# A change to a kernel

A Trainium2 kernel in raw Bass. Each change is traced through the code before it is run; then its result is given, and at the end why.

## The inputs

From the reference program:

~~~python
kernel_name = 'mk_gnn_preln_d1_gnn_r8_a946c1'
~~~

The reference program's inputs, by name, type and shape:

~~~text
x: float32 [12500, 256]
src: int32 [212500]
dst: int32 [212500]
L0_gnn_g0: float32 [256]
L0_gnn_b0: float32 [256]
L0_gnn_W1a: float32 [256, 256]
L0_gnn_b1a: float32 [256]
L0_gnn_g1: float32 [256]
L0_gnn_bt1: float32 [256]
L0_gnn_W1b: float32 [256, 256]
L0_gnn_b1b: float32 [256]
L0_gnn_W2a: float32 [256, 256]
L0_gnn_b2a: float32 [256]
L0_gnn_g2: float32 [256]
L0_gnn_bt2: float32 [256]
L0_gnn_W2b: float32 [256, 256]
L0_gnn_b2b: float32 [256]
~~~

## The kernel

This version passes the check below. Parts that the changes do not touch are left out, as marked.

~~~python
import math
from contextlib import ExitStack
from itertools import islice
import concourse.bass as bass
from concourse import mybir
P = 128
N = 12500
D = 256
E = 212500
KC = D // P
LN_EPS = 1e-5
BN_EPS = 1e-5
NB = (N + P - 1) // P
NPAD = NB * P
LAST = N - (NB - 1) * P
CH = 7
NCH = NB // CH
LB = NCH // 2
NPAIR = NB // 2
PB = 4
DP = 260
PITCH = NB + 2
NPOS = P * PITCH
STRIDES = (4, 5)
TABLE = (1 + len(STRIDES)) * NPOS + 8
LR = 1932
NR = (E + LR - 1) // LR
TAIL = E - (NR - 1) * LR
SORT = 2048
GIVEN = 16 * P
RAW = GIVEN // P
ROWS_OF = [4, 4, 3, 2, 2, 2, 1, 1, 1]
T = len(ROWS_OF)
NT = T * NR
PAIRED = {0: (2, 3), 1: (2, 3), 2: (1, 2), 4: (0, 1), 5: (0, 1), 3: (1,)}
CODED = list(PAIRED)
HOT_AT = {0: 0, 1: 2, 2: 4, 4: 6, 5: 8, 3: 10}
FIRST_AT = {0: 11, 1: 12, 2: 13, 3: 14, 6: 15, 7: 16, 8: 17}
UNITS = 18
PRODUCTS = [([(0, FIRST_AT[t])] if t in FIRST_AT else []) + [(d, HOT_AT[t] + i) for i, d in enumerate(PAIRED.get(t, ()))]
            for t in range(T)]
LAST_PAIRED = max(CODED) + 1
SINGLE = 7
PAIR = 5
SLOT_OVER = [(2 * P, -2.0 ** (32 * 6 - 127)), (3 * P, -2.0 ** (32 * 3 - 127)), (LAST_PAIRED * P, 2.0 ** (32 * 6 - 127))]
SLOT_UNDER = [(2 * P - 1, -2.0 ** (32 * 3 - 127)), (4 * P - 1, 0.0)]
UP = 512
PAD_SRC = 1000 * P + P - 1
SRC_CAP = 13500
REMOVED = float(2 ** 22)
DROPPED = float(2 ** 126)
WHOLE = 1.5 * 2 ** 23
LN_VAR_AT = (12, 47)
LN_REST_AT = (20, 50)
NODES_PER_ROW = LR * N / E
NODE_TOL = 60
LEAST = [g * NODES_PER_ROW - NODE_TOL for g in range(NR)]
BLOCK_END = [max(g for g in range(NR) if LEAST[g] < P * (b + 1)) for b in range(NB)]
BLOCKS_AFTER = [[b for b in range(NB) if BLOCK_END[b] == g] for g in range(NR)]
BLOCKS_REACHED = [min(NB, int(LEAST[g] + 2 * NODE_TOL) // P + 2) for g in range(NR)]
TWICE = 18
ONLY_PAIRS = range(LAST_PAIRED)
ONLY_SINGLES = range(LAST_PAIRED, T)
STORED_FIRST = 3
COPIES_BESIDE = 5
def tiles_of(layer, g):
    return ONLY_PAIRS if layer and g < TWICE else range(T)
TILES = ([(0, g, t) for g in range(NR) for t in range(T)]
         + [(1, g, t) for g in range(TWICE) for t in ONLY_SINGLES]
         + [(1, g, t) for g in range(NR) for t in tiles_of(1, g)])
NUMBER = {tile: k for k, tile in enumerate(TILES)}
def visit(layer, g):
    return layer * (NR + TWICE) + g
def tiles_up_to(layer, g):
    return NUMBER[layer, g, tiles_of(layer, g)[-1]] + 1
RING = 38
LANDINGS = 24
TILE_AT, TILE_BEFORE = [], []
def place_tiles():
    at, holder = 0, [None] * RING
    for k, (_, _, t) in enumerate(TILES):
        n = ROWS_OF[t]
        if at + n > RING:
            at = 0
        TILE_AT.append(at)
        TILE_BEFORE.append(max([h for h in holder[at:at + n] if h is not None] + [k - LANDINGS] * (k >= LANDINGS), default=None))
        holder[at:at + n] = [k] * n
        at += n
place_tiles()
BN_EARLY = max(b for b in range(NB) if BLOCK_END[b - 1] + 4 <= NR - 4)
LAST_PIECES = [(0, 3), (3, 5), (5, 6), (6, 7)]
AT_ONCE = 4
TAKES = NR * RAW // AT_ONCE
QUARTER = 64
assert TWICE % 2 == 0 and BLOCKS_REACHED[TWICE - 1] <= STORED_FIRST * CH and LAST_PAIRED == min(set(range(T)) - set(CODED))
assert NB % (2 * CH) == 0 and TAIL < LR and NR < P and RAW % AT_ONCE == 0
assert all(max(b for b in TILE_BEFORE[:k + 1] if b is not None) >= k - LANDINGS for k in range(LANDINGS, 2 * NT))
assert BLOCK_END[0] >= 1 and len(BLOCKS_AFTER[NR - 1]) == 2 and max(len(x) for x in BLOCKS_AFTER[:NR - 1]) == 1
assert NB * (QUARTER + 1) <= RING * DP and 4 * SORT <= RING * DP and 2 * CH * D <= RING * DP
F32 = mybir.dt.float32
I32 = mybir.dt.int32
I16 = mybir.dt.int16
ALU = mybir.AluOpType
ACT = mybir.ActivationFunctionType
def build(nc, x, src, dst, g0, b0, W1a, b1a, g1, bt1, W1b, b1b, W2a, b2a, g2, bt2, W2b, b2b, out):
    tables = [nc.dram_tensor(f"node_rows_{i}", (TABLE, DP), F32, kind="Internal").ap() for i in range(2)]
    layers = [(W1a, b1a, g1, bt1, W1b, b1b), (W2a, b2a, g2, bt2, W2b, b2b)]
    ctx = ExitStack()
    with ctx:
        def sb(name, shape, dt=F32):
            return ctx.enter_context(nc.sbuf_tensor(name, shape, dt))
        def pb(name, shape):
            return ctx.enter_context(nc.psum_tensor(name, shape, F32))
        def sem(name):
            return ctx.enter_context(nc.semaphore(name))
        acc = sb("acc", [P, (NB + 1) * DP])
        rows = sb("rows", [P, RING * DP])
# ... lines 118 to 124 left out
        work = sb("work", [P, 3 * SORT])
# ... lines 126 to 130 left out
        hots = [work[:, i * UNITS * P:(i + 1) * UNITS * P] for i in range(2)]
        act_major = work[:, 0:CH * D].rearrange("p (u k f) -> p u k f", k=KC, f=P)
        pre_relu = work[:, CH * D:(CH + 2) * D].rearrange("p (u f) -> p u f", f=D)
        gen_diag = work[:, 0:AT_ONCE * P]
        gen_hot = work[:, AT_ONCE * P:2 * AT_ONCE * P]
        gen_rows = work[:, 2 * AT_ONCE * P:2 * AT_ONCE * P + AT_ONCE * (QUARTER + 1)].rearrange(
            "p (j f) -> p j f", f=QUARTER + 1)
# ... lines 138 to 147 left out
        ident = sb("ident", [P, P])
# ... lines 149 to 170 left out
        is_general = sb("is_general", [1, 1], I32)
# ... lines 172 to 191 left out
        agg_ps = [pb(f"agg_ps{i}", [P, 512]) for i in range(2)]
        tr_ps = [pb(f"tr_ps{i}", [P, 512]) for i in range(2)]
# ... lines 194 to 203 left out
        setup_done = sem("setup_done")
# ... lines 205 to 230 left out
        tile_landed = [sem(f"tile_landed{i}") for i in range(LANDINGS)]
        hot_begun = sem("hot_begun")
        onehot_ready = sem("onehot_ready")
        tiles_done = sem("tiles_done")
        walks_done = sem("walks_done")
        sums_added = sem("sums_added")
# ... lines 237 to 243 left out
        gen_turns = sem("gen_turns")
        transposed = sem("transposed")
        pair_measured = sem("pair_measured")
        sum_transposed = sem("sum_transposed")
        sum_taken = sem("sum_taken")
        z_done = sem("z_done")
        z_kept = sem("z_kept")
# ... lines 251 to 261 left out
        def block_of(b):
            return acc[:, bass.ds(b * DP, D)]
        def half_block(b, k):
            return acc[:, bass.ds(b * DP + k * P, P)]
        def chunk_of(c):
            return acc[:, c * (CH * DP):(c + 1) * (CH * DP)].rearrange("p (k f) -> p k f", f=DP)[:, :, 0:D]
        def dram_chunk(dram, c):
            return dram[c * (CH * P):(c + 1) * (CH * P), :].rearrange("(k p) f -> p k f", p=P)
        def short_chunk(dram, sbuf):
            first = (NCH - 1) * CH * P
            cut = first + (CH - 1) * P
            return ((dram[first:cut, :].rearrange("(k p) f -> p k f", p=P), sbuf[:, 0:CH - 1, :]),
                    (dram[cut:N, :], sbuf[0:LAST, CH - 1, :]))
        def x_slot(i):
            return rows[:, i * CH * D:(i + 1) * CH * D].rearrange("p (k f) -> p k f", f=D)
        def at(table, i):
            return table[0:1, bass.ds(i, 1)]
        def tile_rows(k, first, width):
            at_row = (TILE_AT[k] + first) * DP
            return rows[:, at_row:at_row + width]
        def landed(k):
            return 16 * (k // LANDINGS + 1)
        def last_landed(layer, i):
            return landed(max(k for k in range((layer + 1) * NT) if k % LANDINGS == i))
        def by_tile(of, tiles):
            return of[:, :].rearrange("p (g j) -> p j g", j=tiles)
        def bank_tiles(bank):
            return bank[:, :].rearrange("p (j g) -> p j g", g=P)[:, :, 0:NR]
        def places(table, b0, b1):
            return table[0:NPOS, :].rearrange("(p b) f -> p b f", b=PITCH)[:, b0:b1, :]
        def block_rows(b0, b1, step=1):
            return acc[:, :].rearrange("p (b f) -> p b f", f=DP)[:, b0:b1:step, :]
        def strided_places(table, b0, b1):
            for i, stride in enumerate(STRIDES):
                copy = table[(i + 1) * NPOS:(i + 2) * NPOS, :].rearrange("(r p j) f -> r p j f", r=stride, j=PITCH // stride)
                for r in range(stride):
                    first = b0 + (r - b0) % stride
                    n = len(range(first, b1, stride))
                    if n:
                        yield copy[r, :, first // stride:first // stride + n, :], block_rows(first, b1, stride)
        def spare_places(table):
            for b in range(NB, PITCH):
                yield places(table, b, b + 1), block_rows(NB, NB + 1)
                for i, stride in enumerate(STRIDES):
                    copy = table[(i + 1) * NPOS:(i + 2) * NPOS, :].rearrange("(r p j) f -> r p j f", r=stride, j=PITCH // stride)
                    yield copy[b % stride, :, b // stride:b // stride + 1, :], block_rows(NB, NB + 1)
            yield table[TABLE - 8:TABLE, :], acc[0:8, NB * DP:(NB + 1) * DP]
        EDGE_PIECES = ((0, 64), (64, NR - 1 - 64), (NR - 1, 1))
        EDGE_DMAS = 2 * len(EDGE_PIECES)
        CONST_DMAS = 6 + 8
        SPARE = sum(1 for _ in spare_places(tables[0]))
        COPY_DMAS = [sum(1 for _ in strided_places(tables[0], c * CH, (c + 1) * CH)) for c in range(NCH)]
        FIRST_DMAS = [16 * i * (STORED_FIRST + sum(COPY_DMAS[:STORED_FIRST])) for i in (1, 2)]
        TABLE_DMAS = [16 * (NCH - STORED_FIRST + 2 * SPARE), 16 * (2 * (NCH - STORED_FIRST) - 1 + len(LAST_PIECES) + 2 * SPARE)]
        COPIES_DMAS = [16 * i * sum(COPY_DMAS[STORED_FIRST:]) for i in (1, 2)]
        BN = 4
        POOL_LOADED = 5
        POOL_SETUP = 8
        SETUP_PLACES = 8
        SETUP_LANES = 23
        SRC_LIST = [(agg_ps[0], 0, 0, 4), (agg_ps[1], 0, 4, 8), (tr_ps[0], 0, 8, T)]
        LANE_LIST = [(tr_ps[0], 1, 8, T), (tr_ps[1], 0, 0, 4), (mm_ps[0], 0, 4, 8)]
        CODE_PLACES = [(set_ps, 0), (set_ps, 1), (set_ps, 2), (set_ps, 3), (mm_ps[1], 0), (mm_ps[1], 1)]
        def edge_rows(of, at, step, n, width):
            return bass.AP(of.tensor, of.offset + at, [[step, n], [1, width]])
        block = ctx.enter_context(nc.Block())
        @block.sync
        def _(sp):
# ... lines 330 to 349 left out
            def store_rows(t, c, done, count):
                sp.wait_ge(done, count)
                b0, b1 = c * CH, (c + 1) * CH
                sp.dma_start(places(tables[t], b0, b1), block_rows(b0, b1)
                             ).then_inc(first_stored if c < STORED_FIRST else table_stored, 16)
            def copies_of(t):
                for c in range(NCH):
                    for to, of in strided_places(tables[t], c * CH, (c + 1) * CH):
                        yield to, of, first_stored if c < STORED_FIRST else copies_stored
            def store_last_rows():
                for at_block, end in LAST_PIECES:
                    b0, b1 = (NCH - 1) * CH + at_block, (NCH - 1) * CH + end
                    sp.wait_ge(y_out, b1)
                    sp.dma_start(places(tables[1], b0, b1), block_rows(b0, b1)).then_inc(table_stored, 16)
            def store_last(dram, sbuf, stored, first):
                for at_block, end in LAST_PIECES:
                    sp.wait_ge(y_out, first + (NCH - 1) * CH + end)
                    rows_of = dram[((NCH - 1) * CH + at_block) * P:min(dram.shape[0], ((NCH - 1) * CH + end) * P), :]
                    if rows_of.shape[0] % P:
                        to, of = rows_of, sbuf[0:LAST, at_block, :]
                    else:
                        to, of = rows_of.rearrange("(k p) f -> p k f", p=P), sbuf[:, at_block:end, :]
                    sp.dma_start(to, of).then_inc(stored, 16)
# ... lines 373 to 381 left out
            for i, v in enumerate((g0, b0, b1a, g1, bt1, b2a, g2, bt2)):
                sp.dma_start(vec[:, i, :], v.rearrange("(k p) -> p k", p=P),
                             allow_slow_non_contiguous=True).then_inc(consts_loaded, 16)
            copies = copies_of(1)
            for c in range(NCH - 1):
# ... lines 387 to 393 left out
            def load_again(c):
                sp.dma_start(x_slot(c % 2), dram_chunk(x, c)).then_inc(x_again[c % 2], 16)
# ... lines 396 to 408 left out
        def _(pool):
# ... lines 410 to 418 left out
            pool.memset(ones[:, :], 1.0)
            pool.memset(acc[:, :].rearrange("p (b f) -> p b f", f=DP)[:, :, D:DP], 1.0).then_inc(pool_consts, 1)
            done = 0
            def setup(ins):
                nonlocal done
                ins.then_inc(pool_setup, 1)
                done += 1
# ... lines 426 to 441 left out
            def gather(layer, g, t):
                nonlocal freed
                k = NUMBER[layer, g, t]
                before = TILE_BEFORE[k]
                if before is not None and before + 1 > freed:
                    freed = before + 1
                    pool.wait_ge(tiles_done, freed)
                pool.indirect_dma_start(
                    tile_rows(k, 0, ROWS_OF[t] * DP), None, tables[layer][0:NPOS if layer and g < TWICE and t >= LAST_PAIRED else TABLE, :],
                    bass.IndirectOffsetOnAxis(src_all[:, g * T + t:g * T + t + 1], 0)
                ).then_inc(tile_landed[k % LANDINGS], 16)
            for layer in range(2):
                pool.wait_ge(first_stored, FIRST_DMAS[layer])
                pool.wait_ge(table_stored, TABLE_DMAS[layer])
# ... lines 456 to 463 left out
            for i in range(LANDINGS):
                pool.wait_ge(tile_landed[i], last_landed(1, i))
        @block.tensor
        def _(pe):
            pe.sem_inc(y_done, CH)
            pe.sem_inc(sum_transposed, 2)
            pe.wait_ge(setup_done, SETUP_PLACES)
            for of, banks in ((src_rows, raw_ps[0:4]), (dst_rows, raw_ps[4:8])):
                for j in range(RAW):
                    mm = pe.transpose(banks[j // 4][:, (j % 4) * P:(j % 4 + 1) * P], of[:, j * P:(j + 1) * P], ident[:, :])
            mm.then_inc(raw_transposed, 1)
            pe.wait_ge(raw_taken, 1)
            pe.wait_ge(setup_done, SETUP_LANES)
            pe.matmul(agg_ps[0][:, 0:P], ones[:, :], lanes_diag[:, :], start=True, stop=True)
            pe.matmul(agg_ps[0][0:1, P:2 * P], first_block[:, 0:1], ident[:, :], start=True, stop=True
                      ).then_inc(setup_products, 1)
            for b in range(NB):
                pe.wait_ge(h_ready, b // CH + 1)
                for k, bank in enumerate((set_ps, agg_ps[1])):
                    mm = pe.matmul(bank[:, 0:1], half_block(b, k), ones[:, 0:1], start=(b == 0), stop=(b == NB - 1))
            mm.then_inc(bn_summed, 1)
            for q in range(NPAIR):
                if q >= PB:
                    pe.wait_ge(pair_measured, q - PB + 1)
                for u in range(2):
                    for k in range(KC):
                        at_col = (k * 2 + u) * P
                        mm = pe.transpose(pair_ps[q % PB][:, at_col:at_col + P], half_block(2 * q + u, k), ident[:, :])
                mm.then_inc(transposed, 1)
            pe.wait_ge(checks_ready, 1)
            pe.matmul(lane_ps[:, 3 * P:3 * P + 12], ones[:, :], checks[:, :], start=True, stop=True).then_inc(setup_products, 1)
            pe.wait_ge(words_ready, 1)
            pe.wait_ge(pair_measured, NPAIR)
# ... lines 497 to 501 left out
            for t, (bank, place) in zip(CODED, CODE_PLACES):
                mm = pe.transpose(bank[:, place * P:(place + 1) * P], temps[2][:, t * P:(t + 1) * P], ident[:, :])
            mm.then_inc(lists_transposed, 1)
            def shift_product():
                pe.wait_ge(consts_loaded, 16 * CONST_DMAS)
                pe.wait_ge(bn_step, BN)
                for k in range(KC):
                    mm = pe.matmul(set_ps[0:1, 0:D], bn_shift[:, k:k + 1], w_a[0][:, k, :], start=(k == 0), stop=(k == KC - 1))
                mm.then_inc(setup_products, 1)
            def walk(layer):
                width = D + 1 if layer == 0 else D
                def sum_tile(layer, g, t, bank, hot, start, stop):
                    k = NUMBER[layer, g, t]
                    pe.wait_ge(tile_landed[k % LANDINGS], landed(k))
                    for n, (row, unit) in enumerate(PRODUCTS[t]):
                        mm = pe.matmul(bank[:, 0:width], hot[:, unit * P:(unit + 1) * P], tile_rows(k, row, width),
                                       start=(start and n == 0), stop=(stop and n == len(PRODUCTS[t]) - 1))
                    mm.then_inc(tiles_done, 1)
                def sum_row(g, beside=()):
                    pe.wait_ge(onehot_ready, visit(layer, g) + 1)
                    for t in tiles_of(layer, g):
                        if t in beside:
                            beside[t]()
                        sum_tile(layer, g, t, agg_ps[g % 2], hots[g % 2], t == 0, t == tiles_of(layer, g)[-1])
                def sum_singles(g):
                    pe.wait_ge(onehot_ready, visit(layer, g - TWICE) + 1)
                    for t in ONLY_SINGLES:
                        sum_tile(layer, g, t, agg_ps[g % 2], hots[g % 2], t == LAST_PAIRED, t == T - 1)
                def transpose_sum(b, par):
                    pe.wait_ge(sum_taken, b + (layer * NB + 1))
                    for k in range(KC):
                        mm = pe.transpose(tr_ps[par][:, k * P:(k + 1) * P], half_block(b, k), ident[:, :])
                    if layer == 0:
                        mm = pe.matmul(tr_ps[par][0:1, D:D + P], acc[:, b * DP + D:b * DP + D + 1], ident[:, :],
                                       start=True, stop=True)
                    mm.then_inc(sum_transposed, 1)
                def first_product(b, par):
                    pe.wait_ge(sum_taken, b + (layer * NB + 3))
                    pe.wait_ge(z_kept, b + (layer * NB + 1))
                    if layer == 0:
                        pe.wait_ge(setup_done, SETUP_LANES + 1)
                    for o in range(KC):
                        to, last = mm_ps[par][:, o * P:(o + 1) * P], o == KC - 1
                        for k in range(KC):
                            mm = pe.matmul(to, w_a[layer][:, k, o * P:(o + 1) * P], sum_major[:, par, k, :],
                                           start=(o == 0 and k == 0), stop=(last and k == KC - 1 and layer == 1),
                                           skip_group_check=True)
                        if layer == 0:
                            mm = pe.matmul(to, shift_row[0:1, o * P:(o + 1) * P], degree_row[0:1, par, :], start=False,
                                           stop=last, skip_group_check=True)
                    mm.then_inc(z_done, 1)
                def sum_complete(b):
                    pe.wait_ge(sums_added, 2 * (visit(layer, BLOCK_END[b]) + 1))
                with pe.If(pe.value_load(is_general[0:1, 0:1], min_val=0, max_val=1) == 0):
                    def complete(b):
                        sum_complete(b)
                        transpose_sum(b, b % 2)
                    def first_products(g):
                        for b in BLOCKS_AFTER[g]:
                            first_product(b, b % 2)
                    def completes(g):
                        for b in BLOCKS_AFTER[g]:
                            complete(b)
                    if layer:
                        for g in range(TWICE):
                            sum_singles(g)
                    for g in range(NR):
                        if g < NR - 1:
                            sum_row(g)
                        else:
                            sum_row(g, {1: lambda: completes(NR - 2), 2: lambda: first_products(NR - 3),
                                        4: lambda: first_products(NR - 2)})
                        if layer == 0 and g == 1:
                            shift_product()
                        if 2 <= g < NR - 1:
                            first_products(g - 2)
                        if 1 <= g < NR - 1:
                            completes(g - 1)
                    completes(NR - 1)
                    first_products(NR - 1)
                with pe.If(pe.value_load(is_general[0:1, 0:1], min_val=0, max_val=1) == 1):
# ... lines 583 to 586 left out
                    for q in range(D // QUARTER):
                        wide = QUARTER + (layer == 0 and q == D // QUARTER - 1)
                        first_take = (layer * (D // QUARTER) + q) * TAKES
                        with pe.Fori(0, TAKES) as take:
# ... lines 591 to 593 left out
                            with pe.Fori(0, NB) as i:
                                pe.wait_ge(gen_hot_ready, take * (2 * NB) + i + (first_take * 2 * NB + 1))
                                for j in range(AT_ONCE):
                                    mm = pe.matmul(agg_ps[0][:, j * (QUARTER + 1):j * (QUARTER + 1) + wide],
                                                   gen_hot[:, j * P:(j + 1) * P], acc[:, bass.ds(i * DP + q * QUARTER, wide)],
                                                   start=True, stop=True)
                                mm.then_inc(gen_done, 1)
                            pe.wait_ge(gen_added, take * (2 * NB) + (first_take * 2 * NB + NB))
                            pe.sem_inc(gen_turns, 1)
                            with pe.Fori(0, NB) as i:
                                pe.wait_ge(gen_hot_ready, take * (2 * NB) + i + (first_take * 2 * NB + NB + 1))
                                for j in range(AT_ONCE):
                                    mm = pe.matmul(agg_ps[0][:, 0:wide], gen_hot[:, j * P:(j + 1) * P], gen_rows[:, j, 0:wide],
                                                   start=(j == 0), stop=(j == AT_ONCE - 1))
                                mm.then_inc(gen_done, 1)
                    pe.wait_ge(gen_summed, (layer + 1) * (D // QUARTER))
                    pe.sem_inc(tiles_done, 1)
                    for b in range(NB):
                        transpose_sum(b, b % 2)
                        first_product(b, b % 2)
            def second_product(layer):
                for b in range(NB):
                    m = layer * NB + b
                    pe.wait_ge(act_ready, m + 1)
                    pe.wait_ge(y_biased, m + 1)
                    for k in range(KC):
                        mm = pe.matmul(mm_ps[b % 2][:, 0:D], act_major[:, b % CH, k, :], w_b[layer][:, k, :],
                                       start=(k == 0), stop=(k == KC - 1))
                    mm.then_inc(y_done, 1)
            pe.wait_ge(walk_ready, 1)
            for layer in range(2):
# ... lines 625 to 627 left out
        def _(act):
            act.sem_inc(z_kept, 2)
            act.sem_inc(sum_taken, 2)
            def ln_sums(i, k):
                act.wait_ge(x_loaded[k], i * (32 if k == LB - 1 else 16) + 16)
                act.wait_ge(ln_squared, i * LB + max(k - 1, 0))
                first = (i * LB + k) * CH
                for b in range(first, first + CH):
                    ins = act.activation(unread[b % CH], block_of(b), ACT.Copy, accum_out=ln_sum[:, b:b + 1])
                ins.then_inc(ln_summed, 1)
                act.wait_ge(ln_summed, i * LB + k + 1)
                act.activation(ln_less[:, first:first + CH], ln_sum[:, first:first + CH], ACT.Copy, scale=-1.0 / D
                               ).then_inc(ln_centred, 1)
            def ln_squares(i, k):
                act.wait_ge(ln_centred, i * LB + k + 1)
                act.wait_ge(ln_squared, i * LB + k)
                first = (i * LB + k) * CH
                for b in range(first, first + CH):
                    ins = act.activation(unread[b % CH], block_of(b), ACT.Square, bias=ln_less[:, b:b + 1],
                                         accum_out=ln_square[:, b:b + 1])
                ins.then_inc(ln_squared, 1)
            def ln_root_of(i):
                half = slice(i * LB * CH, (i + 1) * LB * CH)
                act.wait_ge(ln_measured, i + 1)
                act.activation(ln_root[:, half], ln_var[:, half], ACT.Sqrt).then_inc(ln_rooted, 1)
            def normalize(i):
                act.wait_ge(ln_ready, i + 1)
                for k in range(LB):
                    for u in range(CH):
                        b = (i * LB + k) * CH + u
                        ins = act.activation(block_of(b), block_of(b), ACT.Relu,
                                             bias=ln_bias[:, b:b + 1], scale=ln_scale[:, b:b + 1])
                    ins.then_inc(h_ready, 1)
            def ln_stats_of(i, k0, k1):
                for k in range(k0, k1):
                    if k < LB:
                        ln_sums(i, k)
                    if k:
                        ln_squares(i, k - 1)
# ... lines 667 to 672 left out
            def bn_root_of(which):
                act.wait_ge(bn_step, which * BN + 2)
                act.activation(bn_root[:, :], bn_var[:, :], ACT.Sqrt).then_inc(bn_rooted, 1)
# ... lines 676 to 704 left out
            def add_self(layer):
                width = D + 1 if layer == 0 else D
                act.wait_ge(self_ready, 1)
                act.wait_ge(first_stored, FIRST_DMAS[layer])
                for b in range(NB):
                    if b == STORED_FIRST * CH:
                        act.wait_ge(table_stored, TABLE_DMAS[layer])
                        act.wait_ge(copies_stored, COPIES_DMAS[layer])
                    to = acc[:, b * DP:b * DP + width]
                    act.activation(to, to, ACT.Identity, scale=self_scale[:, 0:1]).then_inc(self_added, 1)
            def dense(layer):
                add_self(layer)
                if layer == 0:
                    bn_root_of(0)
                    act.wait_ge(consts_loaded, 16 * CONST_DMAS)
                bn_root_of(layer + 1)
                act.wait_ge(bn_step, (2 + layer) * BN)
                for b in range(NB):
                    act.wait_ge(y_done, layer * NB + b + 1)
                    for k in range(KC):
                        ins = act.activation(act_major[:, b % CH, k, :], half_block(b, k), ACT.Relu,
                                             bias=bn_shift[:, k:k + 1], scale=bn_scale[:, k:k + 1])
                    ins.then_inc(act_ready, 1)
# ... lines 728 to 730 left out
        def _(dve):
            dve.sem_inc(y_biased, 2)
            def inverse_root(stage, r, half, var, root, before, done):
                if stage == 0:
                    dve.reciprocal(r, root).then_inc(newton_step, 1)
                if stage == 1:
                    dve.wait_ge(newton_step, before + 1)
                    dve.scalar_tensor_tensor(half, var, -0.5, r, ALU.mult, ALU.mult).then_inc(newton_step, 1)
                if stage == 2:
                    dve.wait_ge(newton_step, before + 2)
                    dve.tensor_tensor(half, half, r, ALU.mult).then_inc(newton_step, 1)
                if stage == 3:
                    dve.wait_ge(newton_step, before + 3)
                    dve.scalar_tensor_tensor(r, half, 1.5, r, ALU.add, ALU.mult).then_inc(done, 1)
            def ln_half_of(i):
                return slice(i * LB * CH, (i + 1) * LB * CH)
            def ln_variances(i):
                dve.wait_ge(ln_squared, (i + 1) * LB)
                half = ln_half_of(i)
                dve.tensor_scalar(ln_var[:, half], ln_square[:, half], 1.0 / D, LN_EPS, ALU.mult, ALU.add).then_inc(ln_measured, 1)
            def ln_rest(i, stage):
                half = ln_half_of(i)
                if stage == 0:
                    dve.wait_ge(ln_rooted, i + 1)
                if stage < 4:
                    inverse_root(stage, ln_scale[:, half], ln_half[:, half], ln_var[:, half], ln_root[:, half], 3 * i, ln_scaled)
                if stage == 4:
                    dve.wait_ge(ln_scaled, i + 1)
                    dve.tensor_tensor(ln_bias[:, half], ln_less[:, half], ln_scale[:, half], ALU.mult).then_inc(ln_ready, 1)
            def ln_beside(n):
                for i in range(2):
                    if n == LN_VAR_AT[i]:
                        ln_variances(i)
                    if 0 <= n - LN_REST_AT[i] < 5:
                        ln_rest(i, n - LN_REST_AT[i])
            done = 0
            def setup(ins):
                nonlocal done
                ins.then_inc(setup_done, 1)
                done += 1
            first_dst = dst_rows[:, 0:1]
# ... lines 772 to 778 left out
            setup(dve.scalar_tensor_tensor(src_above, src_above, 0.0, node_steps, ALU.is_equal, ALU.mult))
            dve.wait_ge(setup_done, done)
            setup(dve.tensor_scalar(src_int, src_int, 7, None, ALU.logical_shift_right))
            dve.wait_ge(setup_done, done)
            setup(dve.scalar_tensor_tensor(src_rows, third_ints[:, 0:GIVEN], float(PITCH), src_int, ALU.mult, ALU.add))
            assert done == SETUP_PLACES
# ... lines 785 to 789 left out
            setup(dve.scalar_tensor_tensor(checks[:, 2:3], first_dst, 0.0, ident[:, 0:1], ALU.is_gt, ALU.mult))
            dve.wait_ge(setup_done, done)
            setup(dve.scalar_tensor_tensor(other[:, 0:LR], src_above, 0.0, keys[:, 0:LR], ALU.add, ALU.add,
                                           accum_out=checks[:, 0:1]))
# ... lines 794 to 797 left out
            setup(dve.memset(keys[:, LR:SORT], REMOVED))
            dve.wait_ge(setup_done, done)
            setup(dve.tensor_scalar(checks[:, 3:4], node_off[:, 1:2], float(NODE_TOL * NODE_TOL), None, ALU.is_gt))
            setup(dve.scalar_tensor_tensor(third[:, 0:LR], src_rows[:, 0:LR], float(P), third[:, 0:LR], ALU.mult, ALU.add))
# ... lines 802 to 804 left out
            def step(ins):
                nonlocal sorted_to
                ins.then_inc(sort_step, 1)
                sorted_to += 1
            def after():
                dve.wait_ge(sort_step, sorted_to)
            dve.wait_ge(setup_done, done)
            step(dve.tensor_tensor(third[:, 0:LR], third[:, 0:LR], node_steps, ALU.subtract))
            after()
            step(dve.scalar_tensor_tensor(keys[:, 0:LR], src_above, -REMOVED, third[:, 0:LR], ALU.mult, ALU.add))
            def sort_rows(beside=None):
                of, to = keys, other
                half, n = 1, 0
# ... lines 818 to 950 left out
            setup(dve.tensor_scalar(check_sum[:, :], lane_ps[:, 3 * P:3 * P + 12], 0.0, 0.0, ALU.add, ALU.add,
                                    accum_out=faults[:, 0:1]))
            dve.wait_ge(setup_done, done)
            dve.tensor_scalar(is_general[:, :], faults[0:1, :], 0.5, None, ALU.is_gt)
            dve.tensor_scalar(self_scale[:, :], faults[:, :], 0.5, 1.0, ALU.is_lt, ALU.add).then_inc(self_ready, 1)
# ... lines 956 to 962 left out
            def measure(half, b):
                for k in range(KC):
                    ins = dve.bn_stats(bn_stats[:, k, bass.ds(b * 6 + 3, 6)], half(k))
                return ins
            def place_of(b):
                return (b - BN_EARLY) % NB
# ... lines 969 to 994 left out
            def shift_of_h():
                dve.wait_ge(consts_loaded, 16 * CONST_DMAS)
                dve.wait_ge(pair_measured, NPAIR)
                scale_and_shift(0, vec[:, 0, :], vec[:, 1, :])
                dve.wait_ge(setup_products, 3)
                dve.tensor_copy(shift_row[:, :], set_ps[0:1, 0:D]).then_inc(setup_done, 1)
            def place(layer, g):
                hot = hots[g % 2]
# ... lines 1003 to 1015 left out
                for t in (4, 5):
                    both = hot[:, HOT_AT[t] * P:(HOT_AT[t] + 1) * P]
                    ins = dve.scalar_tensor_tensor(both, lane_ps[:, 0:P], lanes[:, t:t + 1], both, ALU.is_equal, ALU.add)
                ins.then_inc(onehot_ready, 1)
            def place_singles(g):
                lanes = lane_all[:, g * T + LAST_PAIRED:(g + 1) * T]
                n = T - LAST_PAIRED
                dve.tensor_tensor(hots[g % 2][:, FIRST_AT[LAST_PAIRED] * P:(FIRST_AT[LAST_PAIRED] + n) * P].rearrange("p (j f) -> p j f", f=P),
                                  lanes.unsqueeze(2).to_broadcast([P, n, P]),
                                  lane_ps[:, 0:P].unsqueeze(1).to_broadcast([P, n, P]),
                                  ALU.is_equal).then_inc(onehot_ready, 1)
            def begin_walk(layer):
                with dve.If(dve.value_load(is_general[0:1, 0:1], min_val=0, max_val=1) == 0):
                    for g in range(2):
                        if layer:
                            place_singles(g)
                        else:
                            place(layer, g)
            def walk(layer):
                width = D + 1 if layer == 0 else D
                def add_sums(g, tiles, visits):
                    col = dve.value_load(at(group_col, g), min_val=0, max_val=(NB - 1) * DP)
                    dve.wait_ge(tiles_done, tiles)
                    dve.wait_ge(sums_added, 2 * visits)
                    dve.wait_ge(self_added, layer * NB + BLOCKS_REACHED[g])
                    for of, lanes in ((col, in_first), (col + DP, in_second)):
                        to = acc[:, bass.ds(of, width)]
                        dve.scalar_tensor_tensor(to, agg_ps[g % 2][:, 0:width], lanes[:, g:g + 1], to,
                                                 ALU.mult, ALU.add).then_inc(sums_added, 1)
                def add_row(g):
                    add_sums(g, tiles_up_to(layer, g), visit(layer, g))
                def take_sum(b):
                    dve.wait_ge(sum_transposed, layer * NB + b + 3)
                    if layer == 0:
                        dve.tensor_copy(degree_row[0:1, b % 2, :], tr_ps[b % 2][0:1, D:D + P])
                        for k in range(KC):
                            ins = dve.tensor_scalar(sum_major[:, b % 2, k, :], tr_ps[b % 2][:, k * P:(k + 1) * P],
                                                    bn_scale[:, k:k + 1], None, ALU.mult)
                    else:
                        ins = dve.tensor_copy(sum_major[:, b % 2, :, :].rearrange("p k f -> p (k f)"), tr_ps[b % 2][:, 0:D])
                    ins.then_inc(sum_taken, 1)
                def keep_z(b):
                    dve.wait_ge(z_done, layer * NB + b + 1)
                    for k in range(KC):
                        ins = dve.tensor_scalar(half_block(b, k), mm_ps[b % 2][:, k * P:(k + 1) * P],
                                                vec[:, 2 + 3 * layer, k:k + 1], None, ALU.add)
                    ins.then_inc(z_kept, 1)
                def measure_kept(b, at_place):
                    dve.wait_ge(z_kept, b + (layer * NB + 3))
                    return measure(lambda k: half_block(b, k), at_place)
                def sum_early():
                    count = float(BN_EARLY * P)
                    dve.wait_ge(bn_early, 4 * layer + 1)
                    dve.memset(bn_stats[:, :, 0:1], count).then_inc(bn_early, 1)
                    for k in range(KC):
                        ins = dve.bn_aggr(bn_stats[:, k, 1:3], bn_stats[:, k, 3 + (NB - BN_EARLY) * 6:3 + NB * 6])
                    ins.then_inc(bn_early, 1)
                    dve.wait_ge(bn_early, 4 * layer + 3)
                    dve.tensor_scalar(bn_stats[:, :, 2], bn_stats[:, :, 2], count, None, ALU.mult).then_inc(bn_early, 1)
                with dve.If(dve.value_load(is_general[0:1, 0:1], min_val=0, max_val=1) == 0):
                    def blocks(what, g):
                        for b in BLOCKS_AFTER[g] if g >= 0 else []:
                            what(b)
                    def measure_early(b):
                        ins = measure_kept(b, place_of(b))
                        if b == BN_EARLY - 1:
                            ins.then_inc(bn_early, 1)
# ... lines 1083 to 1171 left out
            def dense(layer):
                dve.wait_ge(z_measured, layer + 1)
                scale_and_shift(layer + 1, vec[:, 3 + 3 * layer, :], vec[:, 4 + 3 * layer, :])
                for b in range(NB):
                    par, c, u = b % 2, b // CH, b % CH
                    if layer == 1 and u == 0:
                        dve.wait_ge(x_again[c % 2], 16 * (c // 2 + 1 + (c == NCH - 1)))
                    dve.wait_ge(y_done, layer * NB + b + 1 + CH)
                    dve.tensor_tensor(pre_relu[:, par, :], mm_ps[par][:, 0:D], bias_b[layer][:, :], ALU.add
                                      ).then_inc(y_biased, 1)
                    dve.wait_ge(y_biased, layer * NB + b + 3)
                    if layer == 0:
                        dve.tensor_scalar(block_of(b), pre_relu[:, par, :], 0.0, None, ALU.max).then_inc(y_out, 1)
                    else:
                        dve.scalar_tensor_tensor(block_of(b), pre_relu[:, par, :], 0.0, x_slot(c % 2)[:, u, :],
                                                 ALU.max, ALU.add).then_inc(y_out, 1)
# ... lines 1188 to 1195 left out
_INS = ["x", "src", "dst"] + [f"L0_gnn_{n}" for n in
                              ("g0", "b0", "W1a", "b1a", "g1", "bt1", "W1b", "b1b", "W2a", "b2a", "g2", "bt2", "W2b", "b2b")]
def kernel(**inputs):
# ... lines 1199 to 1203 left out
    for name in _INS:
        a = np.ascontiguousarray(inputs[name])
        arrays[f"in_{name}"] = a
        aps.append(nc.dram_tensor(f"in_{name}", a.shape, mybir.dt.from_np(a.dtype), kind="ExternalInput").ap())
    out = nc.dram_tensor("out_0", (N, D), F32, kind="ExternalOutput").ap()
# ... lines 1209 to 1212 left out
~~~

## The check

Each version is built for the chip and then run in the instruction-level simulator with its race detector on. The run must end, and the outputs must be finite and agree with the reference within bounds. A version can fail by a data race, a semaphore race, a deadlock, NaN or inf, wrong values, a read of memory that it has not written, or a refusal by the build. The simulator fills memory that was never written with NaN and refuses most reads of bytes that still belong to an earlier tile.

## Change 1, to the kernel above

~~~diff
--- before.py
+++ after.py
@@ -56,6 +56,9 @@
 NODE_TOL = 60
 LEAST = [g * NODES_PER_ROW - NODE_TOL for g in range(NR)]
 BLOCK_END = [max(g for g in range(NR) if LEAST[g] < P * (b + 1)) for b in range(NB)]
+FIRST_END = 13
+assert all(BLOCK_END[b] <= min(b + FIRST_END, NR - 1) for b in range(NB))
+BLOCK_END = [min(b + FIRST_END, NR - 1) for b in range(NB)]
 BLOCKS_AFTER = [[b for b in range(NB) if BLOCK_END[b] == g] for g in range(NR)]
 BLOCKS_REACHED = [min(NB, int(LEAST[g] + 2 * NODE_TOL) // P + 2) for g in range(NR)]
 TWICE = 18
@@ -73,19 +76,20 @@
     return layer * (NR + TWICE) + g
 def tiles_up_to(layer, g):
     return NUMBER[layer, g, tiles_of(layer, g)[-1]] + 1
-RING = 38
-LANDINGS = 24
+RING = 2 * sum(ROWS_OF)
+LANDINGS = 2 * T
+FIRST_ROW = [sum(ROWS_OF[:t]) for t in range(T)]
 TILE_AT, TILE_BEFORE = [], []
+def landing(g, t):
+    return g % 2 * T + t
 def place_tiles():
-    at, holder = 0, [None] * RING
-    for k, (_, _, t) in enumerate(TILES):
-        n = ROWS_OF[t]
-        if at + n > RING:
-            at = 0
+    holder, lander = [None] * RING, [None] * LANDINGS
+    for k, (_, g, t) in enumerate(TILES):
+        at, n = g % 2 * sum(ROWS_OF) + FIRST_ROW[t], ROWS_OF[t]
         TILE_AT.append(at)
-        TILE_BEFORE.append(max([h for h in holder[at:at + n] if h is not None] + [k - LANDINGS] * (k >= LANDINGS), default=None))
+        TILE_BEFORE.append(max([h for h in holder[at:at + n] + [lander[landing(g, t)]] if h is not None], default=None))
         holder[at:at + n] = [k] * n
-        at += n
+        lander[landing(g, t)] = k
 place_tiles()
 BN_EARLY = max(b for b in range(NB) if BLOCK_END[b - 1] + 4 <= NR - 4)
 LAST_PIECES = [(0, 3), (3, 5), (5, 6), (6, 7)]
@@ -94,7 +98,7 @@
 QUARTER = 64
 assert TWICE % 2 == 0 and BLOCKS_REACHED[TWICE - 1] <= STORED_FIRST * CH and LAST_PAIRED == min(set(range(T)) - set(CODED))
 assert NB % (2 * CH) == 0 and TAIL < LR and NR < P and RAW % AT_ONCE == 0
-assert all(max(b for b in TILE_BEFORE[:k + 1] if b is not None) >= k - LANDINGS for k in range(LANDINGS, 2 * NT))
+assert NR % 2 == 0 and all(b is not None and b < k for k, b in enumerate(TILE_BEFORE) if k >= LANDINGS)
 assert BLOCK_END[0] >= 1 and len(BLOCKS_AFTER[NR - 1]) == 2 and max(len(x) for x in BLOCKS_AFTER[:NR - 1]) == 1
 assert NB * (QUARTER + 1) <= RING * DP and 4 * SORT <= RING * DP and 2 * CH * D <= RING * DP
 F32 = mybir.dt.float32
@@ -131,6 +135,7 @@
         hots = [work[:, i * UNITS * P:(i + 1) * UNITS * P] for i in range(2)]
         act_major = work[:, 0:CH * D].rearrange("p (u k f) -> p u k f", k=KC, f=P)
         pre_relu = work[:, CH * D:(CH + 2) * D].rearrange("p (u f) -> p u f", f=D)
+        staged = [work[:, (2 * UNITS * P) + i * DP:(2 * UNITS * P) + (i + 1) * DP] for i in range(2)]
         gen_diag = work[:, 0:AT_ONCE * P]
         gen_hot = work[:, AT_ONCE * P:2 * AT_ONCE * P]
         gen_rows = work[:, 2 * AT_ONCE * P:2 * AT_ONCE * P + AT_ONCE * (QUARTER + 1)].rearrange(
@@ -244,6 +249,7 @@
         gen_turns = sem("gen_turns")
         transposed = sem("transposed")
         pair_measured = sem("pair_measured")
+        block_staged = sem("block_staged")
         sum_transposed = sem("sum_transposed")
         sum_taken = sem("sum_taken")
         z_done = sem("z_done")
@@ -279,10 +285,10 @@
         def tile_rows(k, first, width):
             at_row = (TILE_AT[k] + first) * DP
             return rows[:, at_row:at_row + width]
-        def landed(k):
-            return 16 * (k // LANDINGS + 1)
+        def landed(layer, g):
+            return 16 * (layer * (NR // 2) + g // 2 + 1)
         def last_landed(layer, i):
-            return landed(max(k for k in range((layer + 1) * NT) if k % LANDINGS == i))
+            return landed(layer, NR - 1)
         def by_tile(of, tiles):
             return of[:, :].rearrange("p (g j) -> p j g", j=tiles)
         def bank_tiles(bank):
@@ -449,7 +455,7 @@
                 pool.indirect_dma_start(
                     tile_rows(k, 0, ROWS_OF[t] * DP), None, tables[layer][0:NPOS if layer and g < TWICE and t >= LAST_PAIRED else TABLE, :],
                     bass.IndirectOffsetOnAxis(src_all[:, g * T + t:g * T + t + 1], 0)
-                ).then_inc(tile_landed[k % LANDINGS], 16)
+                ).then_inc(tile_landed[landing(g, t)], 16)
             for layer in range(2):
                 pool.wait_ge(first_stored, FIRST_DMAS[layer])
                 pool.wait_ge(table_stored, TABLE_DMAS[layer])
@@ -510,36 +516,33 @@
                 mm.then_inc(setup_products, 1)
             def walk(layer):
                 width = D + 1 if layer == 0 else D
-                def sum_tile(layer, g, t, bank, hot, start, stop):
-                    k = NUMBER[layer, g, t]
-                    pe.wait_ge(tile_landed[k % LANDINGS], landed(k))
+                def sum_tile(par, t, bank, hot, arrived, start, stop):
+                    pe.wait_ge(tile_landed[landing(par, t)], arrived)
                     for n, (row, unit) in enumerate(PRODUCTS[t]):
-                        mm = pe.matmul(bank[:, 0:width], hot[:, unit * P:(unit + 1) * P], tile_rows(k, row, width),
+                        at_row = (par * sum(ROWS_OF) + FIRST_ROW[t] + row) * DP
+                        mm = pe.matmul(bank[:, 0:width], hot[:, unit * P:(unit + 1) * P], rows[:, at_row:at_row + width],
                                        start=(start and n == 0), stop=(stop and n == len(PRODUCTS[t]) - 1))
                     mm.then_inc(tiles_done, 1)
-                def sum_row(g, beside=()):
-                    pe.wait_ge(onehot_ready, visit(layer, g) + 1)
-                    for t in tiles_of(layer, g):
+                def sum_row(par, g, arrived, tiles, beside=()):
+                    pe.wait_ge(onehot_ready, g + (visit(layer, 0) + 1))
+                    for t in tiles:
                         if t in beside:
                             beside[t]()
-                        sum_tile(layer, g, t, agg_ps[g % 2], hots[g % 2], t == 0, t == tiles_of(layer, g)[-1])
+                        sum_tile(par, t, agg_ps[par], hots[par], arrived, t == tiles[0], t == tiles[-1])
                 def sum_singles(g):
                     pe.wait_ge(onehot_ready, visit(layer, g - TWICE) + 1)
                     for t in ONLY_SINGLES:
-                        sum_tile(layer, g, t, agg_ps[g % 2], hots[g % 2], t == LAST_PAIRED, t == T - 1)
-                def transpose_sum(b, par):
+                        sum_tile(g % 2, t, agg_ps[g % 2], hots[g % 2], landed(layer, g), t == LAST_PAIRED, t == T - 1)
+                def transpose_sum(b, par, of):
                     pe.wait_ge(sum_taken, b + (layer * NB + 1))
                     for k in range(KC):
-                        mm = pe.transpose(tr_ps[par][:, k * P:(k + 1) * P], half_block(b, k), ident[:, :])
+                        mm = pe.transpose(tr_ps[par][:, k * P:(k + 1) * P], of[:, k * P:(k + 1) * P], ident[:, :])
                     if layer == 0:
-                        mm = pe.matmul(tr_ps[par][0:1, D:D + P], acc[:, b * DP + D:b * DP + D + 1], ident[:, :],
-                                       start=True, stop=True)
+                        mm = pe.matmul(tr_ps[par][0:1, D:D + P], of[:, D:D + 1], ident[:, :], start=True, stop=True)
                     mm.then_inc(sum_transposed, 1)
                 def first_product(b, par):
                     pe.wait_ge(sum_taken, b + (layer * NB + 3))
                     pe.wait_ge(z_kept, b + (layer * NB + 1))
-                    if layer == 0:
-                        pe.wait_ge(setup_done, SETUP_LANES + 1)
                     for o in range(KC):
                         to, last = mm_ps[par][:, o * P:(o + 1) * P], o == KC - 1
                         for k in range(KC):
@@ -550,33 +553,61 @@
                             mm = pe.matmul(to, shift_row[0:1, o * P:(o + 1) * P], degree_row[0:1, par, :], start=False,
                                            stop=last, skip_group_check=True)
                     mm.then_inc(z_done, 1)
-                def sum_complete(b):
-                    pe.wait_ge(sums_added, 2 * (visit(layer, BLOCK_END[b]) + 1))
                 with pe.If(pe.value_load(is_general[0:1, 0:1], min_val=0, max_val=1) == 0):
                     def complete(b):
-                        sum_complete(b)
-                        transpose_sum(b, b % 2)
+                        pe.wait_ge(block_staged, layer * NB + b + 1)
+                        transpose_sum(b, b % 2, staged[b % 2])
                     def first_products(g):
                         for b in BLOCKS_AFTER[g]:
                             first_product(b, b % 2)
                     def completes(g):
                         for b in BLOCKS_AFTER[g]:
                             complete(b)
+                    def one_row(g, beside=()):
+                        sum_row(g % 2, g, landed(layer, g), tiles_of(layer, g), beside)
+                    def one_row_and_blocks(g):
+                        one_row(g)
+                        if layer == 0 and g == 1:
+                            shift_product()
+                            pe.wait_ge(setup_done, SETUP_LANES + 1)
+                        if g >= 2:
+                            first_products(g - 2)
+                        if g >= 1:
+                            completes(g - 1)
+                    def rows_by_twos(g0, g1, with_blocks):
+                        assert g0 % 2 == 0 and g1 % 2 == 0 and g1 > g0
+                        tiles = tiles_of(layer, g0)
+                        assert all(tiles_of(layer, g) == tiles for g in range(g0, g1))
+                        assert all(BLOCKS_AFTER[max(g - 1, 0)] == ([g - 1 - FIRST_END] if with_blocks else [])
+                                   and BLOCKS_AFTER[max(g - 2, 0)] == ([g - 2 - FIRST_END] if with_blocks else [])
+                                   for g in range(g0, g1))
+                        with pe.Fori(0, (g1 - g0) // 2) as i:
+                            for par in range(2):
+                                g = i * 2 + (g0 + par)
+                                sum_row(par, g, i * 16 + landed(layer, g0), tiles)
+                                if with_blocks:
+                                    first_product(i * 2 + (g0 + par - 2 - FIRST_END), (par - 2 - FIRST_END) % 2)
+                                    b, b_par = i * 2 + (g0 + par - 1 - FIRST_END), (par - 1 - FIRST_END) % 2
+                                    pe.wait_ge(block_staged, b + (layer * NB + 1))
+                                    transpose_sum(b, b_par, staged[b_par])
                     if layer:
                         for g in range(TWICE):
                             sum_singles(g)
-                    for g in range(NR):
-                        if g < NR - 1:
-                            sum_row(g)
-                        else:
-                            sum_row(g, {1: lambda: completes(NR - 2), 2: lambda: first_products(NR - 3),
-                                        4: lambda: first_products(NR - 2)})
-                        if layer == 0 and g == 1:
-                            shift_product()
-                        if 2 <= g < NR - 1:
-                            first_products(g - 2)
-                        if 1 <= g < NR - 1:
-                            completes(g - 1)
+                        rows_by_twos(0, FIRST_END - 1, False)
+                        begun = FIRST_END - 1
+                        alone = TWICE
+                    else:
+                        one_row_and_blocks(0)
+                        one_row_and_blocks(1)
+                        rows_by_twos(2, FIRST_END - 1, False)
+                        begun = FIRST_END - 1
+                        alone = FIRST_END + 3
+                    for g in range(begun, alone):
+                        one_row_and_blocks(g)
+                    rows_by_twos(alone, NR - 2, True)
+                    one_row_and_blocks(NR - 2)
+                    one_row(NR - 1, {1: lambda: completes(NR - 2), 2: lambda: first_products(NR - 3),
+                                     4: lambda: first_products(NR - 2)})
                     completes(NR - 1)
                     first_products(NR - 1)
                 with pe.If(pe.value_load(is_general[0:1, 0:1], min_val=0, max_val=1) == 1):
@@ -609,7 +640,7 @@
                     pe.wait_ge(gen_summed, (layer + 1) * (D // QUARTER))
                     pe.sem_inc(tiles_done, 1)
                     for b in range(NB):
-                        transpose_sum(b, b % 2)
+                        transpose_sum(b, b % 2, acc[:, b * DP:(b + 1) * DP])
                         first_product(b, b % 2)
             def second_product(layer):
                 for b in range(NB):
@@ -712,11 +743,19 @@
                         act.wait_ge(copies_stored, COPIES_DMAS[layer])
                     to = acc[:, b * DP:b * DP + width]
                     act.activation(to, to, ACT.Identity, scale=self_scale[:, 0:1]).then_inc(self_added, 1)
+            def stage_blocks(layer):
+                width = D + 1 if layer == 0 else D
+                with act.If(act.value_load(is_general[0:1, 0:1], min_val=0, max_val=1) == 0):
+                    for b in range(NB):
+                        act.wait_ge(sums_added, 2 * (visit(layer, BLOCK_END[b]) + 1))
+                        act.wait_ge(sum_transposed, layer * NB + b + 1)
+                        act.copy(staged[b % 2][:, 0:width], acc[:, b * DP:b * DP + width]).then_inc(block_staged, 1)
             def dense(layer):
                 add_self(layer)
                 if layer == 0:
                     bn_root_of(0)
                     act.wait_ge(consts_loaded, 16 * CONST_DMAS)
+                stage_blocks(layer)
                 bn_root_of(layer + 1)
                 act.wait_ge(bn_step, (2 + layer) * BN)
                 for b in range(NB):
~~~

### Trace

1. The diff, in order.
 - Constants: `BLOCK_END` becomes `min(b + 13, NR - 1)`, with an assert.
 - Ring: `RING` 38→40, `LANDINGS` 24→18, slots fixed by `(g % 2, t)`; `TILE_AT`, `TILE_BEFORE` and one assert change.
 - `staged`: two [P, 260] views of `work`. New semaphore `block_staged`.
 - `landed(layer, g)`, `last_landed`, and the index of `tile_landed`.
 - PE walk: `sum_tile`, `sum_row`, `transpose_sum(b, par, of)`; the wait on `setup_done` moves out of `first_product`; `sum_complete` is removed; rows run in `pe.Fori` by twos.
 - ACT: `stage_blocks` copies `acc` blocks to `staged`.

2. Numbers: NR = ceil(212500/1932) = 110, NB = 98, T = 9, sum(ROWS_OF) = 20, nodes per row 113.65. The old `BLOCK_END[b]` is the greatest integer below (128(b+1)+60)/113.65: b=0 gives 1, b=90 gives 103, b=95 gives 108, b=96 gives 109. Against b+13: 13, 103, 108, 109. The assert holds, tight at the end. b=97 is capped at 109. `BLOCKS_AFTER[109]` is [96, 97], every other list has at most one entry, so the old assert holds too. `BN_EARLY`: b-1+13 <= 102 gives 90; the old formula had 101 at b-1=89 and 103 at 90, also 90. Blocks finish later than before, never earlier, so no row added after `BLOCK_END[b]` touches block b.

3. Do the landing counts match? Layer 0: each (par, t) receives 55 gathers. Layer 1: t<6 receives g=0..109; t>=6 receives g=0..17 as singles, then 18..109 in the full rows. That is again 55 each, in ascending g. `landed(0,0)`=16, `landed(0,109)`=880, `landed(1,0)`=896, `landed(1,109)`=1760. `last_landed` agrees for all 18.

4. Could a gather overwrite a slot in use, or share its semaphore with one in flight? `holder` and `lander` name the same earlier tile, that of (g-2, t), and Pool waits `tiles_done >= before + 1`. PE's increment follows its own wait on that landing. For (1,0,0) the predecessor is (0,108,0), number 972; the singles of layer 1 have already raised `freed` beyond 990, so the omitted wait is covered. Tiles 0..17 have None, and from 18 on every tile has a predecessor, as the assert asks. Pool needs the singles to be issued in `TILES` order; lines 456-463 are left out.

5. Does PE read what was gathered? `at_row = (par * 20 + FIRST_ROW[t] + row) * DP` equals `TILE_AT` plus the row. Largest: par 1, t=8 gives row 39, ending at column 10400 = 40*260. In bounds.

6. Loop ranges. Layer 0: rows 0, 1 alone; `rows_by_twos(2, 12, False)`; rows 12..15; `rows_by_twos(16, 108, True)`; 108; 109. Layer 1: `rows_by_twos(0, 12, False)` with tiles 0..5; 12..17; `rows_by_twos(18, 108, True)` with all nine. The asserts: at g=16 `BLOCKS_AFTER[15]` = [2] and g-14 = 2; at g=107 `BLOCKS_AFTER[106]` = [93]; at g=18 in layer 1 the lists are [4] and [3]. All hold. No row is skipped or repeated.

7. Values inside the loop. Layer 0, i=0, par=0: g=16, `onehot_ready >= 17`, arrived 16*(8+1)=144, as `landed(0,16)`. par=1: g=17, 17//2=8, same 144. Middle, i=20, par=1: g=57, arrived 144+320=464=16*29, right. Last, i=45, par=1: g=107, arrived 864=16*54, right. `first_product` has b=g-15, parity (par-15)%2; at g=16 b=1, parity 1. The transpose has b=g-14=2, parity 0. Layer 1: `onehot_ready >= g + 129`, which is visit(1,g)+1. The register expressions have the shape of those already in the general branch.

8. End: row 108 does products of 93 and the transpose of 94; row 109 does 95, then products 94 and 95; then 96, 97. Every block is transposed once and multiplied once.

9. The staging ring. `sum_transposed` starts at 2. ACT for b waits >= layer*98+b+1, hence b-1 transposes of this layer, so block b-2 is finished: `staged[b % 2]` is free. Layer 1, b=0 waits 99, meaning 97 transposes, blocks 0..96; `staged[0]` last held 96. Closed. PE waits `block_staged >= layer*98+b+1`, exactly the copy of b.

10. With `sum_complete` gone from PE, who orders the read of `acc`? ACT waits `sums_added >= 2*(visit(layer, BLOCK_END[b])+1)`, row 13 for b=0, 28 increments. DVE's later `keep_z` write to block b waits `z_done`, which follows PE's transposes, which follow the copy. The read is ordered both ways. Width 257 in layer 0 covers the degree column that PE reads; layer 1 reads only 256.

11. Bytes of `staged`: columns 4608..5128 of 6144. `hots` end at 4608; `act_major`, `pre_relu` and the gen views lie lower. A setup view may reach the same columns (lines 138-147 are left out), but PE's printed setup transposes precede its tiles, and ACT's first copy comes after row 13's sums. An unseen persistent view there cannot be ruled out from print.

12. Does ACT in `stage_blocks` block anyone? Layer 0: `add_self` scales all blocks first, `bn_root_of(0)` serves `shift_of_h`, then staging. `bn_root_of(1)` follows and is needed only after the walk. DVE's sums wait on `self_added`, already issued ahead. PE at row g waits on the copy for row g-1, whose sums need only tiles already done. No cycle appears. `is_general` is written by DVE just before the instruction that raises `self_ready`, and `add_self` waits on that. `act.copy` from SBUF to SBUF is legal on ScalarE; the Trainium skill's table of SBUF ports gives ACT one read and one write port.

13. The moved wait: `setup_done >= SETUP_LANES + 1` now stands in PE's stream at g=1, after `shift_product`. DVE's `shift_of_h` waits `setup_products >= 3`, just supplied. Could DVE reach it only after adding row 2? That would hang, since row 2 is behind PE's wait in `shift_product` for `bn_step >= BN`. The call's position in the DVE walk is left out. Rows 0 and 1 are placed by `begin_walk`, so any position up to before `add_row(2)` is live. In the general branch, `take_sum(0)` already uses `bn_scale` of that step, and PE waits on `sum_taken`, so `shift_row` should be covered there, subject to the unseen call order.

14. PSUM: `tr_ps`, `mm_ps` and `agg_ps` keep their `sum_taken`, `z_kept` and `onehot_ready` waits. The Trainium skill's PSUM page requires engines to be kept apart by bank and quadrant; ACT's new copy touches no PSUM. Space: `rows` grows by 2080 bytes; printed large tensors are 102960 + 41600 + 24576 = 169136 of about 212992, the rest is unseen.

15. Weighing: no printed line shows a fault. The riskiest new access is ACT's copy into `staged[b % 2]` beside PE's transposes, closed by `act.wait_ge(sum_transposed, layer * NB + b + 1)` and `pe.wait_ge(block_staged, ...)`. The residual doubt is the early `setup_done` wait, then hidden space. The forecast is a pass.

Verdict before the run: it passes the check (chance of passing: 82 in 100).

### Result

The version passed the check. It also gave the right result on a Trainium2 chip.

## Why change 1 passed

A near version deadlocked:

~~~text
DeadlockException: Deadlock detected!
simulate(): machine quiescent with 20 timeline(s) still parked — deadlock:
  Core 0: DVE waits for ACT, ACT waits for DVE.
  The program has branches, so an instruction said to be still to come may never run.
  Core 0: DVE is stuck at I-16124 (Reciprocal, kernel.py:774): bn_rooted (Sem130) is 0 and must be >= 1. ACT I-14443 (Activation, kernel.py:706) would add 1, but comes 197 ins
~~~

From that version to this one:

~~~diff
--- before.py
+++ after.py
@@ -753,8 +753,8 @@
             def dense(layer):
                 add_self(layer)
-                stage_blocks(layer)
                 if layer == 0:
                     bn_root_of(0)
                     act.wait_ge(consts_loaded, 16 * CONST_DMAS)
+                stage_blocks(layer)
                 bn_root_of(layer + 1)
                 act.wait_ge(bn_step, (2 + layer) * BN)
~~~

The easiest place to break was the order inside ACT's `dense(0)`. `stage_blocks` first waits `sums_added >= 2*(visit(0, 13)+1)` = 28, the sums of rows 0 to 13. DVE alone adds those, two per row.

DVE also needs a root from ACT early in layer 0. PE's `shift_product` at row 1 waits `bn_step >= BN`, which `shift_of_h` on DVE supplies in `scale_and_shift(0, ...)`. So the first `bn_rooted` increment must come before ACT's wait on row 13. Here `bn_root_of(0)` stands before `stage_blocks(layer)`, and ACT's stream runs in that order.

The near version had the two reversed. Its message shows DVE at a Reciprocal with `bn_rooted` 0, needing 1, and the ACT Activation that would add it still to come (the text breaks off at "197 ins"). The message does not name ACT's own wait; it is likely the one on `sums_added`, closing the cycle DVE to ACT to DVE.

The rule, from the code and the message: an engine must issue what another needs before it waits on that other's later work. The staging slots hold by `sum_transposed >= layer*NB + b + 1` and `block_staged >= layer*NB + b + 1`.

The trace in hindsight. The forecast was right. Step 12 decided it: "`bn_root_of(0)` serves `shift_of_h`, then staging" is exactly the order that the near version lacks, though the trace did not say what the reverse order would do and step 15 ranked the staging slots as the greater risk. Steps 4, 11, 13 and 14 leaned on left-out lines: the gather order, other views of `work`, where DVE calls `shift_of_h`, and hidden space. The pass settles space and the call's position on the path run. It also shows no conflict over the `staged` columns there. Which value of `is_general` the check's inputs give is not printed, so the other branch counts as not run.

To carry over. When a loop of waits on another engine's progress is inserted into an in-order engine stream, list every increment that stands after it in that stream and check that the other engine does not need one of them to make that progress.
